# A change to a kernel

A Trainium2 kernel in raw Bass. Each change is traced through the code before it is run; then its result is given, and at the end why.

## The inputs

From the reference program:

~~~python
kernel_name = 'mk_flamingo_gated_d1_seqx_r4_5d6da5'
~~~

The reference program's inputs, by name, type and shape:

~~~text
x: float32 [4, 1024, 256]
ctx_1024: float32 [4, 154, 256]
g_xattn: float32 [1]
g_ffn: float32 [1]
L0_xattn_Wk: float32 [256, 256]
L0_xattn_Wv: float32 [256, 256]
L0_xattn_Wq: float32 [256, 256]
L0_xattn_Wo: float32 [256, 256]
L0_xattn_p_params: float32 [16, 9]
L0_ffn_gate_w: float32 [8, 256]
L0_ffn_correction_bias: float32 [8]
L0_ffn_Wg: float32 [8, 256, 128]
L0_ffn_Wu: float32 [8, 256, 128]
L0_ffn_Wd: float32 [8, 128, 256]
L0_ffn_Wg_s: float32 [256, 128]
L0_ffn_Wu_s: float32 [256, 128]
L0_ffn_Wd_s: float32 [128, 256]
~~~

## The kernel

This version passes the check below. Parts that the changes do not touch are left out, as marked.

~~~python
from contextlib import ExitStack
import concourse.bass as bass
import numpy as np
from concourse import mybir
F32 = mybir.dt.float32
F32R = mybir.dt.float32r
ALU = mybir.AluOpType
ACT = mybir.ActivationFunctionType
AX_X = mybir.AxisListType.X
P = 128
B, S, D = 4, 1024, 256
KL = 154
K1 = KL - P
KPAD = 160
H, HD = 16, 16
DIST = 4
E, I = 8, 128
NT = S // P
C = D // P
HALF = 512
NSTK = H // 2
PAIR = 2 * KL
SW = PAIR + 2 * DIST
NG = H // 4
SCALE = HD ** -0.5
EPS = 1e-5
NEG = -1e30
NE1 = E + 1
ROUTE_SCALE = 2.5
CONST = {}
_at = 0
for _name, _width in (("odd", 2), ("rot", 16), ("band0", P), ("band1", 32), ("causal1", 32), ("head", H),
                      ("mhalf", 4), ("eps", 4), ("strip", 4), ("ident", P), ("causal0", P), ("expert", E + 1),
                      ("lower4", 16), ("lower8", E * E)):
    CONST[_name] = (_at, _at + _width)
    _at += _width
NKEPT = CONST["ident"][0]
NCONST = _at
def constants():
    c = np.zeros((P, NCONST), np.float32)
    p = np.arange(P)[:, None]
    def put(name, value):
        lo, hi = CONST[name]
        c[:, lo:hi] = value
    put("ident", np.eye(P))
    put("odd", (p // HD) % 2 == np.arange(2)[None])
    r, j = np.divmod(np.arange(16)[None], 4)
    put("rot", (p - r) % 4 == j)
# ... lines 49 to 64 left out
def attention(nc, outer, ctx, x1, tg, t):
    def sb(name, shape, dt=F32, where=ctx):
        return where.enter_context(nc.sbuf_tensor(name, shape, dt))
    def sem(name):
        return outer.enter_context(nc.semaphore(name))
    TU = NT // 2
# ... lines 71 to 74 left out
    ex = sb("ex", [P, 2, 5, HALF], where=outer)
    raw = sb("raw", [P, NG, HALF], where=outer)
    dent = sb("dent", [P, H * HALF // P], where=outer)
    at = sb("at", [P, 2, HALF], where=outer)
    wqh, wql = sb("wqh", [P, C, D], F32R), sb("wql", [P, C, D], F32R)
    wk, wv = sb("wk", [P, C, NSTK, 96]), sb("wv", [P, C, D])
    xn = sb("xn", [P, TU, D])
    xth, xtl = sb("xth", [P, C, HALF], F32R), sb("xtl", [P, C, HALF], F32R)
    qh, ql = sb("qh", [P, C, HALF], F32R), sb("ql", [P, C, HALF], F32R)
    cst = sb("cst", [P, NKEPT])
    def con(name, p0=0, p1=P):
        lo, hi = CONST[name]
        return cst[p0:p1, lo:hi]
    rel = sb("rel", [P, 2 * DIST + 1])
    reld = sb("reld", [P, DIST])
    relm = sb("relm", [P, 2, DIST])
    relh, rell = sb("relh", [P, 2, DIST], F32R), sb("rell", [P, 2, DIST], F32R)
    idr, cmask = sb("idr", [P, P], F32R), sb("cmask", [P, P], F32R)
    ctxb = sb("ctxb", [P, C, KPAD])
    stats, mv = sb("stats", [P, TU, 6]), sb("mv", [P, TU, 2])
    veps, rstd = sb("veps", [P, TU]), sb("rstd", [P, TU])
    km = sb("km", [96, NSTK, SW], F32R)
    ks = sb("ks", [P, NSTK, PAIR], F32R)
    k2 = sb("k2", [P, NSTK, P], F32R)
    qs = sb("qs", [P, NSTK, S], F32R)
    vs = sb("vs", [P, D + 64])
    sx = sb("sx", [P, 2, NSTK, SW])
    relc, rotc, relr = sb("relc", [P, H, DIST]), sb("rotc", [P, H, 4, DIST]), sb("relr", [P, H, 4])
    d0, d1 = sb("d0", [P, H, P]), sb("d1", [P, H, 32])
    kp = d0[0:96, :, :].rearrange("p h k -> p (h k)")[:, 0:NSTK * KL].rearrange("p (s k) -> p s k", s=NSTK)
    tp = sb("tp", [P, H, 32])
    mx, nm = sb("mx", [P, NT, H]), sb("nm", [P, NT, 2 * H])
    mt = sb("mt", [2 * H, HALF], F32R)
    wq = raw[:, 0, :].rearrange("p (c d) -> p c d", c=C)
    den_d = nc.dram_tensor("den_d", (4, NG * HALF), F32).ap()
    rden_d = nc.dram_tensor("rden_d", (4, NG * HALF), F32).ap()
    W = [ctx.enter_context(nc.psum_tensor(f"work{i}", [P, HALF], F32)) for i in range(2)]
    SM = ctx.enter_context(nc.psum_tensor("smax", [P, 2, HALF], F32))
    STP = ctx.enter_context(nc.psum_tensor("sT", [P, 2, HALF], F32))
    ST = [STP[:, i, :] for i in range(2)]
    M_START = (SM, STP)
    OT = [ctx.enter_context(nc.psum_tensor(f"oT{i}", [P, HALF], F32)) for i in range(2)]
    x_in, w_in, c_in = [sem(f"x_in{i}") for i in range(B)], sem("w_in"), sem("ctx_in")
    kv_in, x_first = sem("wk_wv_wo_in"), sem("x_first_half_in")
    const_set, pool_set, wq_set, rel_set = sem("const_set"), sem("pool_set"), sem("wq_set"), sem("rel_set")
    rel_step = sem("rel_step")
    waited = sem("waited")
    g_set = sem("g_set")
    stat_s, mv_s, veps_s, rstd_s, xn_s = sem("stat"), sem("mv"), sem("veps"), sem("rstd"), sem("xn")
    xT_ps, xT_hi, work_free = sem("xT_ps"), sem("xT_hi"), sem("work_free")
    k_ps, kp_s, kh_s, kl_s, v_ps = sem("k_ps"), sem("kp"), sem("k_hi"), sem("k_lo"), sem("v_ps")
    q_ps, q_hi = sem("q_ps"), sem("q_hi")
    ks_in, k2_s, v_s = [sem(f"ks_in{g}") for g in range(NG)], sem("k2"), sem("v")
    qs_in, ms_in = [[sem(f"qs_in{h}{part}") for part in range(2)] for h in range(2)], sem("ms_in")
    sm_ps, sx_s, mx_s = sem("scores_ps"), sem("sx"), sem("mx")
    relc_s, d_s, sadd_s, sub_s = sem("relc"), sem("d"), sem("sadd"), sem("sub")
    sub0_s = sem("sub0")
    nmh_s, nm_s, mT_ps, mT_s = sem("nm_hi"), sem("nm"), sem("mT_ps"), sem("mT")
    st_ps, exp_s, pv_ps, raw_s = sem("sT_ps"), sem("exp"), sem("pv_ps"), sem("raw")
    shift_in, den_out, den_in, rden_s, rden_out, rden_in = sem("shift_in"), sem("den_out"), sem("den_in"), sem("rden"), sem("rden_out"), sem("rden_in")
    at_s, y_ps = sem("at"), sem("y_ps")
    NI = 20
    NW0, NWORK = 13, 18
    X_USE, V_USE, Q_USE, K_USE, M_USE, Y_USE = (0, 11), 2, (3, 13), 5, (8, 15), (9, 16)
    K_PARTS = (range(0, 3), range(3, 6), range(6, 8))
    K_STEP, K_READ = (12, 13, 14, 14, 15, 15, 16, 16), (15, 16, 17)
    M0, NM = 3, TU * NSTK // 2
    DIVIDE, TILE0 = ((13, 14), (12, 13)), (10, 11)
    def m_tile(h, p):
        return (0, 2, 1, 3)[p // NG] if h == 0 else TU + p // NG
    def m_stacks(p):
        s = 2 * (0, 2, 1, 3)[p % NG]
        return slice(s, s + 2)
    def body(unit, b, first=False, last=False):
        unit(b, 0, not first, not last)
        unit(b, 1, True, not last)
    def batches(eng, unit):
        body(unit, 0, first=True)
        with eng.Fori(0, B - 2) as k:
            body(unit, k + 1)
        body(unit, B - 1, last=True)
    def scores_done(eng):
        eng.wait_ge(st_ps, NI * 2 * B)
    def exp_done(eng):
        eng.wait_ge(exp_s, NI * 2 * B)
    def raw_done(eng):
        eng.wait_ge(raw_s, NG * 2 * B)
    def residual_done(eng):
        eng.wait_ge(work_free, NW0 + NWORK * B + Y_USE[0] + 2)
    def sync(sp, load_weights):
        for dst, src in ((cst[:], t["cst"][:, 0:NKEPT]), (raw[:, 1, 0:2 * P], t["cst"][:, NKEPT:NKEPT + 2 * P])):
            sp.dma_start(dst, src).then_inc(w_in, 16)
        sp.dma_start(x1[:, 0:TU, :], t["x"][0][:, 0:TU, :]).then_inc(x_first, 16)
        for dst, src in ((raw[:, 0, :], t["wq"].rearrange("p c d -> p (c d)")), (rel[:], t["rel"]), (gates[:], t["gates"])):
            sp.dma_start(dst, src).then_inc(w_in, 16)
        sp.dma_start(ctxb[:], t["ctx"][0]).then_inc(c_in, 16)
        sp.dma_start(wk[:], t["wk"]).then_inc(kv_in, 16)
        sp.dma_start(wv[:], t["wv"]).then_inc(kv_in, 16)
        sp.dma_start(x1[:, TU:NT, :], t["x"][0][:, TU:NT, :]).then_inc(x_in[0], 16)
        sp.dma_start(wo[:], t["wo"]).then_inc(kv_in, 16)
        sp.wait_ge(kv_in, 3 * 16)
        for i in range(1, B):
            sp.dma_start(x1[:, i * NT:(i + 1) * NT, :], t["x"][i]).then_inc(x_in[i], 16)
        def q_stack(h, part):
            n = slice(h * HALF, (h + 1) * HALF)
            for r, src in enumerate((qh, ql, qh)):
                for i in (2 * part, 2 * part + 1):
                    sp.dma_start(qs[32 * r:32 * r + 32, i::4, n].bitcast(F32),
                                 src[32 * i:32 * i + 32, :, :].bitcast(F32)).then_inc(qs_in[h][part], 16)
        def k_stack(g):
            sp.dma_start(ks[0:96, 2 * g:2 * g + 2, :].bitcast(F32), km[:, 2 * g:2 * g + 2, 0:PAIR].bitcast(F32))\
                .then_inc(ks_in[g], 16)
        def m_stack(b, h):
            q0 = HALF // 2 if h == 0 else 0
            sp.wait_ge(mT_s, 2 * b + h + 1)
            sp.dma_start(qs[96:128, :, h * HALF + q0:(h + 1) * HALF].bitcast(F32),
                         mt[:, q0:HALF].unsqueeze(1).broadcast_to([32, NSTK, HALF - q0]).bitcast(F32)).then_inc(ms_in, 16)
        def divisors(u):
            sp.wait_ge(raw_s, NG * (u + 1))
            sp.dma_start(den_d.rearrange("j (g n) -> j g n", g=NG), raw[HD::32, :, :]).then_inc(den_out, 16)
            sp.wait_ge(den_out, 16 * (u + 1))
            sp.dma_start(dent[:], den_d.rearrange("j (p n) -> (j p) n", p=32)).then_inc(den_in, 16)
            for j in range(4):
                sp.dma_start(raw[32 * j + HD:32 * j + 32, 0:2, :], raw[32 * j:32 * j + HD, 2:4, :]).then_inc(shift_in, 16)
            sp.wait_ge(rden_s, u + 1)
            sp.dma_start(rden_d.rearrange("j (p n) -> (j p) n", p=32), dent[:]).then_inc(rden_out, 16)
            sp.wait_ge(rden_out, 16 * (u + 1))
            for j in range(4):
                for k in range(2):
                    sp.dma_start(at[32 * j + HD * k:32 * j + HD * (k + 1), :, :].rearrange("p g n -> p (g n)"),
                                 rden_d[j:j + 1, 2 * k * HALF:2 * (k + 1) * HALF].broadcast_to([HD, 2 * HALF]))\
                        .then_inc(rden_in, 16)
        def unit(b, h, carry, ahead):
            u = 2 * b + h
            if h == 0 and ahead:
# ... lines 210 to 234 left out
            elif ahead:
                m_stack(b + 1, 0)
                sp.wait_ge(st_ps, NI * (u + 1))
                k_stack(NG - 1)
        sp.wait_ge(work_free, 4)
        for part in range(2):
            q_stack(0, part)
        sp.wait_ge(kl_s, 2)
        for g in range(NG):
            k_stack(g)
        sp.wait_ge(work_free, 12)
        for part in range(2):
            q_stack(1, part)
        m_stack(0, 0)
        batches(sp, unit)
        divisors(2 * B - 1)
    def gpsimd(pool):
        nc.gpsimd.memset(va[:], 0.0).then_inc(pool_set, 1)
        nc.gpsimd.memset(vb[:], 0.0).then_inc(pool_set, 1)
        nc.gpsimd.memset(tp[:], 0.0).then_inc(pool_set, 1)
        nc.gpsimd.memset(k2[:].bitcast(F32), 0.0).then_inc(pool_set, 1)
        pool.wait_ge(w_in, 5 * 16)
        def rstd_of(u):
            pool.wait_ge(mv_s, TU * (u + 1))
            nc.gpsimd.tensor_tensor(veps[:], mv[:, :, 1], con("eps"), ALU.add).then_inc(veps_s, 1)
            pool.wait_ge(veps_s, u + 1)
            nc.gpsimd.tensor_tensor(rstd[:], veps[:], con("mhalf"), ALU.pow).then_inc(rstd_s, 1)
        def short_chunk(b):
            pool.wait_ge(kl_s, 2 * (b + 1))
            pool.nop().then_inc(waited, 1)
            for par in range(2):
                src = km[:, par::2, 0:PAIR].rearrange("p s (j k) -> p s j k", j=2)[:, :, :, P:KL]
                dst = k2[0:96, par::2, :].rearrange("p s (q k) -> p s q k", q=4)[:, :, 2 * par:2 * par + 2, 0:K1]
                nc.gpsimd.tensor_copy(dst, src).then_inc(k2_s, 1)
        def values(use):
            pool.wait_ge(work_free, use + 1)
            pool.nop().then_inc(waited, 1)
            nc.gpsimd.tensor_copy(va[:, :, 0:HD], vs[:, 0:D].rearrange("p (h d) -> p h d", h=H)).then_inc(v_s, 1)
            strip = con("strip").unsqueeze(1).unsqueeze(3).broadcast_to([P, NG, 4, HD])
            nc.gpsimd.tensor_tensor(vb[:, :, :, 0:HD], strip,
                                    vs[:, D:D + 64].rearrange("p (g d) -> p g d", g=NG).unsqueeze(2)
                                    .broadcast_to([P, NG, 4, HD]), ALU.mult).then_inc(v_s, 1)
        def near(b, start):
            for i, (dt, band, width) in enumerate(((d0, "band0", P), (d1, "band1", 32))):
                n = 6 * b + 3 * i
                pool.wait_ge(sx_s, 16 * b + 8 * (i + 1))
                if i == 0 and not start:
                    pool.wait_ge(sadd_s, 4 * b)
                if not (i == 0 and start):
                    pool.wait_ge(d_s, 3 * b + i)
                pool.nop().then_inc(waited, 1)
                src = sx[:, i, :, PAIR:SW].rearrange("p s (j d) -> p s j d", j=2)
                nc.gpsimd.tensor_copy(relc[:].rearrange("p (s j) d -> p s j d", j=2), src).then_inc(relc_s, 1)
                pool.wait_ge(relc_s, 2 * b + i + 1)
                rot = con("rot").rearrange("p (r d) -> p r d", r=4).unsqueeze(1).broadcast_to([P, H, 4, DIST])
                nc.gpsimd.tensor_tensor(rotc[:], relc[:].unsqueeze(2).broadcast_to([P, H, 4, DIST]), rot,
                                        ALU.mult).then_inc(rel_step, 1)
                pool.wait_ge(rel_step, n + 1)
                nc.gpsimd.tensor_tensor(rotc[:, :, :, 0:2], rotc[:, :, :, 0:2], rotc[:, :, :, 2:4],
                                        ALU.add).then_inc(rel_step, 1)
                pool.wait_ge(rel_step, n + 2)
                nc.gpsimd.tensor_tensor(relr[:], rotc[:, :, :, 0], rotc[:, :, :, 1], ALU.add).then_inc(rel_step, 1)
                pool.wait_ge(rel_step, n + 3)
                nc.gpsimd.tensor_tensor(
                    dt[:].rearrange("p h (a r) -> p h a r", r=4),
                    relr[:].unsqueeze(2).broadcast_to([P, H, width // 4, 4]),
                    con(band).rearrange("p (a r) -> p a r", r=4).unsqueeze(1).broadcast_to([P, H, width // 4, 4]),
                    ALU.mult).then_inc(d_s, 1)
                if i == 0:
                    pool.wait_ge(sadd_s, 4 * b + 2)
                    keys = sx[:, 0, :, 0:PAIR].rearrange("p s (j k) -> p s j k", j=2)[:, :, :, 0:P]
                    largest = mx[:, 0, :].rearrange("p (s j) -> p s j", j=2).unsqueeze(3).broadcast_to([P, NSTK, 2, P])
                    nc.gpsimd.tensor_tensor(keys, keys, largest, ALU.subtract).then_inc(sub0_s, 1)
            pool.wait_ge(d_s, 3 * b + 2)
            nc.gpsimd.tensor_tensor(d1[:], d1[:], con("causal1").unsqueeze(1).broadcast_to([P, H, 32]),
                                    ALU.add).then_inc(d_s, 1)
        def unit(b, h, carry, ahead):
            u = 2 * b + h
            if ahead:
                rstd_of(u + 2)
            if carry and h == 0:
                pool.wait_ge(pv_ps, NG * u)
                values(NW0 + NWORK * (b - 1) + V_USE)
            if h == 1 and ahead:
                near(b + 1, False)
                pool.wait_ge(st_ps, NI * (u + 1))
                short_chunk(b + 1)
        rstd_of(0)
        rstd_of(1)
        short_chunk(0)
        values(7)
        near(0, True)
        batches(pool, unit)
    def scalar(act):
        act.wait_ge(w_in, 5 * 16)
        nc.scalar.activation(tg[:], gates[:], ACT.Tanh).then_inc(g_set, 1)
        nc.scalar.copy(idr[:], raw[:, 1, 0:P]).then_inc(const_set, 1)
        nc.scalar.mul(wqh[:], wq, SCALE).then_inc(wq_set, 1)
        def constants_late():
            nc.scalar.copy(cmask[:], raw[:, 1, P:2 * P]).then_inc(const_set, 1)
            act.wait_ge(rel_set, 3)
            for r, src in enumerate((relh, relh, rell)):
                nc.scalar.copy(km[32 * r:32 * r + 32, :, PAIR:SW],
                               src[0:32, :, :].rearrange("p j d -> p (j d)").unsqueeze(1)
                               .broadcast_to([32, NSTK, 2 * DIST])).then_inc(const_set, 1)
        def selectors():
            act.wait_ge(pool_set, 4)
            for par in range(2):
                nc.scalar.copy(k2[96:128, par::2, :].rearrange("p s (q k) -> p s q k", q=4)
                               [:, :, 2 * par:2 * par + 2, 0:K1],
                               con("head", 96, 128).rearrange("p (s j) -> p s j", j=2)[:, par::2, :].unsqueeze(3)
                               .broadcast_to([32, NG, 2, K1])).then_inc(const_set, 1)
            nc.scalar.copy(ks[96:128, :, :].rearrange("p s (j k) -> p s j k", j=2),
                           con("head", 96, 128).rearrange("p (s j) -> p s j", j=2).unsqueeze(3)
                           .broadcast_to([32, NSTK, 2, KL])).then_inc(const_set, 1)
        def x_hi(u, use):
            for c in range(C):
                act.wait_ge(xT_ps, 2 * u + c + 1)
                nc.scalar.copy(xth[:, c, :], W[(use + c) % 2][:]).then_inc(xT_hi, 1)
        def k_hi(b, start):
            act.wait_ge(kp_s, 3 * (b + 1))
            if not start:
                act.wait_ge(sm_ps, 4 * NM * b)
                act.wait_ge(k2_s, 2 * b)
                for g in range(NG):
                    act.wait_ge(ks_in[g], 16 * b)
            for j in range(2):
                nc.scalar.mul(km[:, :, j * KL:(j + 1) * KL], kp, con("odd", 0, 96)[:, j:j + 1]).then_inc(kh_s, 1)
        def q_out(u, use, chunks=range(C)):
            for c in chunks:
                act.wait_ge(q_ps, 2 * u + c + 1)
                nc.scalar.copy(qh[:, c, :], W[(use + c) % 2][:]).then_inc(q_hi, 1)
        def near(b, p, bank=SM):
            for k in range(2):
                act.wait_ge(sm_ps, 4 * NM * b + 2 * p + k + 1)
                nc.scalar.copy(sx[:, m_tile(0, p), m_stacks(p).start + k, :], bank[:, k, 0:SW]).then_inc(sx_s, 1)
        def raw_out(u, g, start=False):
            act.wait_ge(pv_ps, NG * u + g + 1)
            if not start:
                act.wait_ge(at_s, 2 * (u - 1) + g % 2 + 1)
            nc.scalar.copy(raw[:, g, :], OT[g % 2][:]).then_inc(raw_s, 1)
        def unit(b, h, carry, ahead):
            u = 2 * b + h
            for i in range(NI):
                g = i // 5
                q0 = P if h == 0 and i % 5 == 4 else 0
                if i % 5 == 0 and not (h == 0 and not carry and g < 2):
                    act.wait_ge(pv_ps, NG * u + g - 1)
                act.wait_ge(st_ps, NI * u + i + 1)
                nc.scalar.activation(ex[:, g % 2, i % 5, q0:HALF], ST[i % 2][:, q0:HALF], ACT.Exp).then_inc(exp_s, 1)
                if i == 5 and carry:
                    raw_out(u - 1, 3, start=(h == 1 and isinstance(b, int) and b == 0))
                if i == 6 and ahead:
                    x_hi(u + 2, NW0 + X_USE[h])
# ... lines 389 to 417 left out
    def vector(dve):
        dve.wait_ge(pool_set, 4)
        nc.vector.memset(va[:, :, HD:HD + 1], 1.0)
        for j in range(4):
            last_one = nc.vector.memset(vb[32 * j:32 * j + K1, :, j, HD:HD + 1], 1.0)
        last_one.then_inc(pool_set, 1)
        def norm_stats(b, h):
            u = 2 * b + h
            for i in range(TU):
                nc.vector.bn_stats(stats[:, i, :], x1[:, b * NT + TU * h + i, :]).then_inc(stat_s, 1)
            dve.wait_ge(stat_s, TU * (u + 1))
            dve.nop().then_inc(waited, 1)
            for i in range(TU):
                nc.vector.bn_aggr(mv[:, i, :], stats[:, i, :]).then_inc(mv_s, 1)
        def normalised(b, h, tiles=range(TU), start=False):
            u = 2 * b + h
            dve.wait_ge(rstd_s, u + 1)
            if not start:
                dve.wait_ge(xT_ps, 2 * u)
            for i in tiles:
                nc.vector.tensor_scalar(xn[:, i, :], x1[:, b * NT + TU * h + i, :], mv[:, i, 0:1], rstd[:, i:i + 1],
                                        ALU.subtract, ALU.mult).then_inc(xn_s, 1)
        def x_lo(u, use):
            for c in range(C):
                dve.wait_ge(xT_hi, 2 * u + c + 1)
                nc.vector.tensor_tensor(xtl[:, c, :], W[(use + c) % 2][:], xth[:, c, :], ALU.subtract)\
                    .then_inc(work_free, 1)
        def q_lo(u, use, chunks=range(C)):
            for c in chunks:
                dve.wait_ge(q_hi, 2 * u + c + 1)
                nc.vector.tensor_tensor(ql[:, c, :], W[(use + c) % 2][:], qh[:, c, :], ALU.subtract)\
                    .then_inc(work_free, 1)
        def k_in(b, use, part):
            stk = K_PARTS[part]
            dve.wait_ge(k_ps, 3 * b + part + 1)
            nc.vector.tensor_scalar(kp[:, stk.start:stk.stop, :],
                                    W[use % 2][0:96, 0:len(stk) * KL].rearrange("p (s k) -> p s k", s=len(stk)),
                                    rel[0:96, 2 * DIST:], None, ALU.add).then_inc(kp_s, 1)
            dve.wait_ge(kp_s, 3 * b + part + 1)
            nc.vector.nop().then_inc(work_free, 1)
        def v_in(b, use, start):
            dve.wait_ge(v_ps, b + 1)
            if not start:
                dve.wait_ge(v_s, 2 * b)
            nc.vector.tensor_copy(vs[:], W[use % 2][:, 0:D + 64]).then_inc(work_free, 1)
        def k_lo(b):
            for j in range(2):
                lo = km[64:96, :, j * KL:(j + 1) * KL]
                dve.wait_ge(kh_s, 2 * b + j + 1)
                nc.vector.scalar_tensor_tensor(lo, kp[64:96, :, :], con("odd", 64, 96)[:, j:j + 1], lo,
                                               ALU.mult, ALU.subtract).then_inc(kl_s, 1)
        def maximum(b, h, p, bank=SM):
            for k in range(2):
                stk = m_stacks(p).start + k
                dve.wait_ge(sm_ps, 2 * NM * (2 * b + h) + 2 * p + k + 1)
                nc.vector.reduce_max(mx[:, m_tile(h, p), 2 * stk:2 * stk + 2],
                                     bank[:, k, 0:PAIR].rearrange("p (j k) -> p j k", j=2), AX_X).then_inc(mx_s, 1)
        def by_stack(ap):
            return ap.rearrange("p (s j) k -> p s j k", j=2)
        def over(ap, n):
            return ap.rearrange("p (s j) -> p s j", j=2).unsqueeze(3).broadcast_to([P, NSTK, 2, n])
        def tile0(b, part):
            keys = sx[:, 0, :, 0:PAIR].rearrange("p s (j k) -> p s j k", j=2)[:, :, :, 0:P]
            if part == 0:
                dve.wait_ge(d_s, 3 * b + 1)
                nc.vector.tensor_tensor(keys, keys, by_stack(d0[:]), ALU.add).then_inc(sadd_s, 1)
            else:
                dve.wait_ge(sadd_s, 4 * b + 1)
                nc.vector.reduce_max(mx[:, 0, :], keys, AX_X).then_inc(sadd_s, 1)
        def tile1(b, part):
            keys = sx[:, 1, :, 0:PAIR].rearrange("p s (j k) -> p s j k", j=2)
            if part == 0:
                dve.wait_ge(d_s, 3 * b + 3)
                nc.vector.tensor_tensor(keys[:, :, :, P - DIST:KL], keys[:, :, :, P - DIST:KL],
                                        by_stack(d1[:, :, 0:K1 + DIST]), ALU.add).then_inc(sadd_s, 1)
            elif part == 1:
                dve.wait_ge(sadd_s, 4 * b + 3)
                nc.vector.reduce_max(mx[:, 1, :], keys, AX_X).then_inc(sadd_s, 1)
            else:
                dve.wait_ge(sadd_s, 4 * b + 4)
                for half in (slice(0, NSTK // 2), slice(NSTK // 2, NSTK)):
                    nc.vector.tensor_tensor(keys[:, half, :, 0:P], keys[:, half, :, 0:P],
                                            over(mx[:, 1, :], P)[:, half], ALU.subtract).then_inc(sub_s, 1)
                    if half.start == 0:
                        nc.vector.tensor_tensor(by_stack(tp[:, :, 0:K1]), keys[:, :, :, P:KL], over(mx[:, 1, :], K1),
                                                ALU.subtract).then_inc(sub_s, 1)
        def minus_max(b, h, start=False):
            r = slice(2 if h == 0 else TU, TU * (h + 1))
            dve.wait_ge(mx_s, 48 * b + (16 if h == 0 else 48))
            if not start:
                dve.wait_ge(mT_ps, 2 * b + h)
            nc.vector.tensor_scalar(nm[:, r, 0:H].bitcast(F32R), mx[:, r, :], -1.0, None, ALU.mult).then_inc(nmh_s, 1)
            dve.wait_ge(nmh_s, 2 * b + h + 1)
            nc.vector.scalar_tensor_tensor(nm[:, r, H:2 * H], mx[:, r, :], -1.0, nm[:, r, 0:H],
                                           ALU.mult, ALU.subtract).then_inc(nm_s, 1)
        def max_out(b, h, use, start=False):
            u = 2 * b + h
            q0 = HALF // 2 if h == 0 else 0
            dve.wait_ge(mT_ps, u + 1)
            if not start:
                dve.wait_ge(ms_in, 16 * u)
            nc.vector.tensor_copy(mt[:, q0:HALF], W[use % 2][0:32, q0:HALF]).then_inc(mT_s, 1)
            dve.wait_ge(mT_s, u + 1)
            nc.vector.nop().then_inc(work_free, 1)
        def reciprocals(u):
            dve.wait_ge(den_in, 16 * (u + 1))
            nc.vector.reciprocal(dent[:], dent[:]).then_inc(rden_s, 1)
        def divide(u, groups=range(2)):
            dve.wait_ge(rden_in, 128 * (u + 1))
            dve.wait_ge(shift_in, 64 * (u + 1))
            for g in groups:
                nc.vector.tensor_tensor(at[:, g, :], raw[:, g, :], at[:, g, :], ALU.mult).then_inc(at_s, 1)
        def residual(b, h, pr, use):
            dve.wait_ge(y_ps, 2 * (2 * b + h) + pr + 1)
            tile = b * NT + TU * h + 2 * pr
            xs = x1[:, bass.ds(tile, 2), :]
            nc.vector.scalar_tensor_tensor(xs, W[use % 2][:].rearrange("p (t d) -> p t d", t=2), tg[:, 0:1], xs,
                                           ALU.mult, ALU.add).then_inc(work_free, 1)
        def unused(n, b, use):
            dve.wait_ge(work_free, NW0 + NWORK * b + use)
            dve.sem_inc(work_free, n)
# ... lines 539 to 594 left out
        for j in range(2):
            nc.vector.tensor_scalar(relm[:, j, :], reld[:], con("odd")[:, j:j + 1], None, ALU.mult)
            last_one = nc.vector.tensor_scalar(relh[:, j, :], reld[:], con("odd")[:, j:j + 1], None, ALU.mult)
        last_one.then_inc(rel_set, 1)
        dve.wait_ge(rel_set, 2)
        nc.vector.tensor_tensor(rell[:], relm[:], relh[:], ALU.subtract).then_inc(rel_set, 1)
# ... lines 601 to 627 left out
        def last_residual():
            unused(Y_USE[0], B, 0)
            for pr in range(2):
                residual(B - 1, 1, pr, NW0 + Y_USE[0] + pr)
        return lambda: reciprocals(2 * B - 1), lambda: divide(2 * B - 1), last_residual
    def tensor(pe):
# ... lines 634 to 637 left out
        def work(b, use):
            pe.wait_ge(work_free, NW0 + NWORK * b + use - 1)
            return W[(NW0 + use) % 2]
        START = NWORK - NW0
        def transposes(u, b, use, chunks=range(C)):
            for c in chunks:
                if not (isinstance(u, int) and u == 0):
                    pe.wait_ge(work_free, NW0 + NWORK * b + use + c - 1)
                w = W[(NW0 + use + c) % 2]
                pe.wait_ge(xn_s, TU * (u + 1))
                for j in range(TU):
                    last_one = nc.tensor.transpose(w[:, j * P:(j + 1) * P], xn[:, j, c * P:(c + 1) * P], ident)
                last_one.then_inc(xT_ps, 1)
        def keys(b, use_b, use, stacks=range(NSTK)):
            for s in stacks:
                part, k = s // 3, s % 3
                if k == 0:
                    pe.wait_ge(c_in, 16 * (b + 1))
                    pe.wait_ge(work_free, NW0 + NWORK * use_b + use + part - 1)
                for c in range(C):
                    last_one = nc.tensor.matmul(W[(NW0 + use + part) % 2][0:96, k * KL:(k + 1) * KL], wk[:, c, s, :],
                                                ctxb[:, c, 0:KL], start=(c == 0), stop=(c == C - 1))
                if s + 1 == K_PARTS[part].stop:
                    last_one.then_inc(k_ps, 1)
        def values_in(b, use_b, use, parts=range(5)):
            for part in parts:
                if part == 0:
                    pe.wait_ge(c_in, 16 * (b + 1))
                    pe.wait_ge(work_free, NW0 + NWORK * use_b + use - 1)
                w = W[(NW0 + use) % 2]
                j = part - 1
                for c in range(C):
                    if part == 0:
                        nc.tensor.matmul(w[:, 0:D], ctxb[:, c, 0:P], wv[:, c, :], start=(c == 0), stop=(c == C - 1))
                    else:
                        last_one = nc.tensor.matmul(w[32 * j:32 * j + 32, D:D + 64], ctxb[:, c, P:KPAD],
                                                    wv[:, c, :].rearrange("p (g j d) -> p g j d", g=NG, j=4)[:, :, j, :],
                                                    start=(c == 0), stop=(c == C - 1))
                if part == 4:
                    last_one.then_inc(v_ps, 1)
        def queries(use_b, x_use, use, pieces=range(4)):
            for m, c in (divmod(piece, C) for piece in pieces):
                if c == 0:
                    pe.wait_ge(work_free, NW0 + NWORK * use_b + x_use + 2)
                    pe.wait_ge(work_free, NW0 + NWORK * use_b + use + m - 1)
                w = W[(NW0 + use + m) % 2]
                for k, (wa, xa) in enumerate(((wql, xth), (wqh, xtl), (wqh, xth))):
                    last_one = nc.tensor.matmul(w[:], wa[:, c, m * P:(m + 1) * P], xa[:, c, :],
                                                start=(c == 0 and k == 0), stop=(c == C - 1 and k == 2))
                if c == C - 1:
                    last_one.then_inc(q_ps, 1)
        def max_scores(b, h, p, k):
            if p in (0, 2) and k == 0:
                pe.wait_ge(qs_in[h][p // 2], 16 * 6 * (b + 1))
            if h == 0 and p == 0 and k == 0:
                pe.wait_ge(kl_s, 2 * (b + 1))
            if h == 1:
                pe.wait_ge(mx_s, 48 * b + 15 + 2 * p + k)
            elif p == 0:
                pe.wait_ge(mx_s, 48 * b - 1 + k)
            elif p <= 4:
                pe.wait_ge(sx_s, 16 * b + 2 * p - 1 + k)
            elif p <= 8:
                pe.wait_ge(mx_s, 48 * b + 2 * p - 9 + k)
            elif p <= 12:
                pe.wait_ge(sx_s, 16 * b + 2 * p - 9 + k)
            else:
                pe.wait_ge(mx_s, 48 * b + 2 * p - 17 + k)
            stack_scores(m_tile(h, p), p, k, SM)
        def stack_scores(tile, p, k, bank):
            width = SW if tile < 2 else PAIR
            s = m_stacks(p).start + k
            last_one = nc.tensor.matmul(bank[:, k, 0:width], qs[0:96, s, tile * P:(tile + 1) * P], km[:, s, 0:width],
                                        start=True, stop=True)
            if tile == 0:
                last_one = nc.tensor.matmul(bank[:, k, 0:PAIR].rearrange("p (j k) -> p j k", j=2)[:, :, 0:P], idr[:],
                                            cmask[:].unsqueeze(1).broadcast_to([P, 2, P]), start=False, stop=True,
                                            skip_group_check=True)
            last_one.then_inc(sm_ps, 1)
        def max_T(b, h, use_b, use):
            w = work(use_b, use)
            pe.wait_ge(nm_s, 2 * b + h + 1)
            for j in range(2 - 2 * h, TU):
                last_one = nc.tensor.transpose(w[0:32, j * P:(j + 1) * P], nm[:, TU * h + j, :], ident)
            last_one.then_inc(mT_ps, 1)
        def score(b, h, step, start):
            u = 2 * b + h
            g, i = divmod(step, 5)
            if not (start and step < 2):
                pe.wait_ge(exp_s, NI * u + step - 1)
            if step == 0:
                pe.wait_ge(ms_in, 16 * (u + 1))
            if h == 0:
                if step == 0:
# ... lines 732 to 742 left out
            if i < 4:
                s, j = divmod(4 * g + i, 2)
                if h == 0:
                    for k in range(2):
                        nc.tensor.transpose(out[:, k * P:(k + 1) * P], sx[:, k, s, j * KL:j * KL + P], ident)
                last_one = nc.tensor.matmul(out[:, q0:HALF], ks[:, s, j * KL:j * KL + P], qs[:, s, q], start=True,
                                            stop=True)
            else:
                if h == 0:
                    nc.tensor.transpose(out[:, P:2 * P], tp[:, 4 * g:4 * g + 4, :].rearrange("p h k -> p (h k)"), ident)
                for k in range(2):
                    last_one = nc.tensor.matmul(out[:, q0:HALF], k2[:, 2 * g + k, :], qs[:, 2 * g + k, q],
                                                start=(k == 0), stop=(k == 1))
            last_one.then_inc(st_ps, 1)
        def values(b, h, g, i, start=False):
            u = 2 * b + h
            short = i // 2
            if i % 2 == 0:
                pe.wait_ge(exp_s, NI * u + 5 * g + 4 + short)
            if i == 0:
                if not (start and g < 2):
                    pe.wait_ge(raw_s, NG * u + g - 1)
                if h == 0 and g == 0:
                    pe.wait_ge(v_s, 2 * (b + 1))
            q0 = P if h == 0 and short else 0
            for j in (2 * (i % 2), 2 * (i % 2) + 1):
                e = ex[:, g % 2, 4 if short else j, q0:HALF]
                v = vb[:, g, j, :] if short else va[:, 4 * g + j, :]
                last_one = nc.tensor.matmul(OT[g % 2][32 * j:32 * j + 32, q0:HALF], v, e, start=not short, stop=bool(short))
            if i == 3:
                last_one.then_inc(pv_ps, 1)
        def project(b, h, pr, use_b, use):
            pe.wait_ge(at_s, 2 * (2 * b + h + 1))
            w = work(use_b, use)
            for k in range(2):
                j = 2 * pr + k
                for g in range(2):
                    last_one = nc.tensor.matmul(w[:, k * D:(k + 1) * D], at[:, g, j * P:(j + 1) * P], wo[:, g, :],
                                                start=(g == 0), stop=(g == 1))
            last_one.then_inc(y_ps, 1)
        def unit(b, h, carry, ahead):
            u = 2 * b + h
            start = h == 0 and not carry
            for i in range(NI):
# ... lines 787 to 796 left out
                if i in (5, 6) and ahead:
                    transposes(u + 2, b, X_USE[h], (i - 5,))
                if i in (7, 8) and ahead and h == 0:
                    values_in(b + 1, b, V_USE, ((0, 1), (2, 3, 4))[i - 7])
                if i in (9, 10, 11, 12) and ahead:
                    queries(b, X_USE[h], Q_USE[h], (i - 9,))
                if ahead and h == 0:
                    keys(b + 1, b, K_USE, [s for s in range(NSTK) if K_STEP[s] == i])
                if i == 19:
                    if h == 0 or ahead:
                        max_T(b + h, 1 - h, b, M_USE[h])
                    if carry:
                        for pr in range(2):
                            project(b - 1 + h, 1 - h, pr, b, Y_USE[h] + pr)
        transposes(0, -1, START)
        queries(-1, START, START + 2)
        pe.wait_ge(kv_in, 3 * 16)
        keys(0, -1, START + 4)
        values_in(0, -1, START + 7)
        transposes(1, -1, START + 8)
        pe.wait_ge(pool_set, 5)
        pe.wait_ge(const_set, 5)
        for p in range(NM):
            if p == NM // 2:
                queries(-1, START + 8, START + 10)
            if p in (0, 2):
                pe.wait_ge(qs_in[0][p // 2], 16 * 6)
            if p == 0:
                pe.wait_ge(kl_s, 2)
            for k in range(2):
                if 2 <= p < 6:
                    pe.wait_ge(sx_s, 2 * p - 3 + k)
                elif 6 <= p < 10:
                    pe.wait_ge(mx_s, 2 * p - 11 + k)
                elif 10 <= p < 14:
                    pe.wait_ge(sx_s, 2 * p - 11 + k)
                elif p >= 14:
                    pe.wait_ge(mx_s, 2 * p - 19 + k)
                stack_scores(m_tile(0, p), p, k, M_START[p % 2])
        max_T(0, 0, -1, START + 12)
        pe.wait_ge(const_set, 8)
        batches(pe, unit)
        for i in range(4):
            values(B - 1, 1, NG - 1, i)
        def finish():
            for pr in range(2):
                project(B - 1, 1, pr, B, Y_USE[0] + pr)
        return finish
    return sync, gpsimd, scalar, vector, tensor, scores_done, exp_done, raw_done, residual_done
def experts(nc, ctx, x1, tg, t, out, attend):
    (attend_sync, attend_gpsimd, attend_scalar, attend_vector, attend_tensor, scores_done, exp_done, raw_done,
     residual_done) = attend
    def sb(name, shape, dt=F32):
        return ctx.enter_context(nc.sbuf_tensor(name, shape, dt))
    def sem(name):
        return ctx.enter_context(nc.semaphore(name))
    TB = HALF // P
    NBLK = B * S // HALF
    NR = 2 * E + 1
    XW = 2 * C * I + D
    wx = sb("wx", [P, NE1, XW])
    cst = sb("cst2", [P, NCONST])
    def con(name, p0=0, p1=P):
        lo, hi = CONST[name]
        return cst[p0:p1, lo:hi]
# ... lines 862 to 884 left out
    R = 3
    sg = sb("sg", [P, R, HALF])
    hh, hl = sb("hh", [P, R, HALF], F32R), sb("hl", [P, R, HALF], F32R)
    def bank(name):
        return ctx.enter_context(nc.psum_tensor(name, [P, HALF], F32))
    PY = [bank("py0"), bank("py1")]
    PG = [bank("pg0"), bank("pg1")]
    PM, PC = bank("pm"), bank("pc")
    PU = [bank("pu0"), bank("pu1")]
    w_in, c_in = [sem(f"wx_in{e}") for e in range(NE1)], sem("const_in")
    w_hi, w_lo, gst_s, tab_s = sem("wx_hi"), sem("wx_lo"), sem("router_set"), sem("tables_set")
    stat_s, mv_s, veps_s, rstd_s, xn_s = sem("stat_b"), sem("mv_b"), sem("veps_b"), sem("rstd_b"), sem("xn_b")
    t_ps, t_hi, misc_free = sem("xT_ps_b"), sem("xT_hi_b"), sem("misc_free")
    gl_ps, lgT_s, lg_ps, sc_s = sem("router_ps"), sem("router_out"), sem("logits_ps"), sem("scores_set")
# ... lines 899 to 904 left out
    RG = 2
    PER = 2 * NE1
    NROUTE = 20
    LAST = NBLK // 2 - 1
    def turns(eng, item):
        item(0, 0, False)
        item(0, 1, False)
        with eng.Fori(0, LAST) as k:
            for i in range(2, PER + 2):
                item(k, i, False)
        for i in range(2, PER):
            item(LAST, i, True)
    def place(k, i, last):
        return 2 * k + i // NE1, i % NE1, not (last and i >= NE1)
    @block.sync
    def _(sp):
        def load_weights():
            for dst, src in ((cst[:], t["cst"]), (bias[:], t["bias"]), (gw[:], t["gw"])):
                sp.dma_start(dst, src).then_inc(c_in, 16)
            for e in range(NE1):
                sp.dma_start(wx[:, e, :], t["wx"][:, e, :]).then_inc(w_in[e], 16)
        attend_sync(sp, load_weights)
        with sp.Fori(0, NBLK) as n:
            sp.wait_ge(fin_s, 2 * (n + 1))
            sp.nop().then_inc(waited, 1)
            sp.dma_start(out[n], x1[:, bass.ds(n * TB, TB), :]).then_inc(out_s, 16)
        sp.wait_ge(out_s, 16 * NBLK)
    @block.gpsimd
    def _(pool):
        attend_gpsimd(pool)
        scores_done(pool)
        nc.gpsimd.memset(gst[:].bitcast(F32), 0.0).then_inc(gst_s, 1)
        nc.gpsimd.memset(cwc[:], 1.0).then_inc(gst_s, 1)
        pool.sem_inc(hl_done, R)
        pool.wait_ge(c_in, 3 * 16)
        def rstd_of(n):
            pool.wait_ge(mv_s, TB * (n + 1))
            nc.gpsimd.tensor_tensor(veps[:], mv[:, :, 1], con("eps"), ALU.add).then_inc(veps_s, 1)
            pool.wait_ge(veps_s, n + 1)
            nc.gpsimd.tensor_tensor(rstd[:], veps[:], con("mhalf"), ALU.pow).then_inc(rstd_s, 1)
        def hidden_lo(k, i):
            m = PER * k + i
            pool.wait_ge(hh_s, m + 1)
            pool.wait_ge(hid_free, m + 1)
            nc.gpsimd.tensor_tensor(hl[:, i % R, :], sg[:, i % R, :], hh[:, i % R, :], ALU.subtract).then_inc(hl_done, 1)
        def item(k, i, last):
            n, e, ahead = place(k, i, last)
            hidden_lo(k, i)
            if not last and e == NE1 - 1:
                rstd_of(n + 2)
# ... lines 955 to 958 left out
    def _(act):
# ... lines 960 to 966 left out
        def x_hi(n, slot, chunks=range(C)):
            if not (isinstance(n, int) and n == 0):
                act.wait_ge(gu_ps, 1 + NE1 * (n - 1))
            for c in chunks:
                act.wait_ge(t_ps, 2 * n + c + 1)
                nc.scalar.copy(xh[:, slot, c, :], PM[:]).then_inc(t_hi, 1)
        def scores(n):
            act.wait_ge(lg_ps, n + 1)
            act.wait_ge(route, NROUTE * n)
            nc.scalar.activation(sc[:], PM[:, 0:TB * E].rearrange("p (t e) -> p t e", t=TB), ACT.Sigmoid)\
                .then_inc(sc_s, 1)
        def silu(k, i):
            m = PER * k + i
            act.wait_ge(gu_ps, 1 + m + 1)
            act.wait_ge(hl_done, m + 1)
            nc.scalar.activation(sg[:, i % R, :], PG[i % RG][:], ACT.Silu).then_inc(sg_s, 1)
        def hidden_hi(k, i):
            m = PER * k + i
            act.wait_ge(h_done, m + R + 1)
            act.wait_ge(hid_free, m + 1)
            nc.scalar.copy(hh[:, i % R, :], sg[:, i % R, :]).then_inc(hh_s, 1)
        def item(k, i, last):
            n, e, ahead = place(k, i, last)
            if not (last and i == PER - 1):
                silu(k, i + 1)
            hidden_hi(k, i)
            if ahead and e in (1, 2):
                x_hi(n + 1, (i // NE1 + 1) % 2, (e - 1,))
            if ahead and e == 4:
                scores(n + 1)
# ... lines 997 to 1006 left out
    def _(dve):
# ... lines 1008 to 1018 left out
        def norm_stats(n):
            for i in range(TB):
                nc.vector.bn_stats(stats[:, i, :], x1[:, n * TB + i, :]).then_inc(stat_s, 1)
            dve.wait_ge(stat_s, TB * (n + 1))
            dve.nop().then_inc(waited, 1)
            for i in range(TB):
                nc.vector.bn_aggr(mv[:, i, :], stats[:, i, :]).then_inc(mv_s, 1)
        def normalised(n):
            dve.wait_ge(rstd_s, n + 1)
            dve.wait_ge(t_ps, 2 * n)
            for i in range(TB):
                nc.vector.tensor_scalar(xn[:, i, :], x1[:, n * TB + i, :], mv[:, i, 0:1], rstd[:, i:i + 1],
                                        ALU.subtract, ALU.mult).then_inc(xn_s, 1)
        def x_lo(n, slot, chunks=range(C)):
            for c in chunks:
                dve.wait_ge(t_hi, 2 * n + c + 1)
                nc.vector.tensor_tensor(xl[:, slot, c, :], PM[:], xh[:, slot, c, :], ALU.subtract).then_inc(misc_free, 1)
        def router_out(n):
            dve.wait_ge(gl_ps, n + 1)
            dve.wait_ge(lg_ps, n)
            nc.vector.tensor_copy(lgT[:], PM[0:2 * E, :]).then_inc(misc_free, 1)
        def routing(n, part):
            at = [0 if part == 0 else 8]
            def step(ins):
                ins.then_inc(route, 1)
                at[0] += 1
                dve.wait_ge(route, NROUTE * n + at[0])
            def along(ap, axis, shape):
                return ap.unsqueeze(axis).broadcast_to(shape)
            def lower(k):
                return con(f"lower{k}").rearrange("p (a b) -> p a b", a=k).unsqueeze(1).broadcast_to([P, TB, k, k])
            tt = nc.vector.tensor_tensor
            if part == 0:
# ... lines 1052 to 1078 left out
        def weights_in(n, slot):
            dve.wait_ge(ct_ps, n + 1)
            if not (isinstance(n, int) and n == 0):
                dve.wait_ge(cb_ps, 1 + NE1 * (n - 1))
            nc.vector.tensor_copy(cwt[:, slot, :], PM[0:NR, :]).then_inc(misc_free, 1)
        def product(k, i):
            m = PER * k + i
            dve.wait_ge(sg_s, m + 1)
            nc.vector.tensor_tensor(sg[:, i % R, :], PU[i % RG][:], sg[:, i % R, :], ALU.mult).then_inc(gu_free, 1)
            dve.wait_ge(gu_free, m + RG + 1)
            dve.wait_ge(cb_ps, 1 + m + 1)
            dve.wait_ge(hl_done, m + 1)
            nc.vector.tensor_tensor(sg[:, i % R, :], PC[:], sg[:, i % R, :], ALU.mult).then_inc(h_done, 1)
        def residual(n):
            for pr in range(2):
                if pr == 0:
                    dve.wait_ge(y_ps, n + 1)
                else:
                    dve.wait_ge(hid_free, NE1 * (n + 1) + R)
                xs = x1[:, bass.ds(n * TB + 2 * pr, 2), :]
                nc.vector.scalar_tensor_tensor(xs, PY[pr][:].rearrange("p (t d) -> p t d", t=2), tg[:, 1:2], xs,
                                               ALU.mult, ALU.add).then_inc(fin_s, 1)
# ... lines 1101 to 1138 left out
        residual(NBLK - 1)
    @block.tensor
    def _(pe):
        attend_finish = attend_tensor(pe)
# ... lines 1143 to 1146 left out
        pe.wait_ge(tab_s, 3)
        ident = con("ident")
        pe.wait_ge(gst_s, 3)
        def split3(a, b):
            return ((a[0], b[1]), (a[1], b[0]), (a[0], b[0]))
        def transposes(n, chunks=range(C)):
            for c in chunks:
                pe.wait_ge(misc_free, 4 * n + c + 1)
                if c == 0:
                    pe.wait_ge(xn_s, TB * (n + 1))
                for j in range(TB):
                    last = nc.tensor.transpose(PM[:, j * P:(j + 1) * P], xn[:, j, c * P:(c + 1) * P], ident)
                last.then_inc(t_ps, 1)
        def router(n, slot):
            pe.wait_ge(misc_free, 4 * n + 3)
            for c in range(C):
                for k, xa in enumerate((xl, xh)):
                    last = nc.tensor.matmul(PM[:], gst[:, c, :], xa[:, slot, c, :], start=(c == 0 and k == 0),
                                            stop=(c == C - 1 and k == 1))
            last.then_inc(gl_ps, 1)
        def logits(n):
            pe.wait_ge(misc_free, 4 * n + 4)
            for j in range(TB):
                last = nc.tensor.matmul(PM[:, j * E:(j + 1) * E], lgT[:, j * P:(j + 1) * P],
                                        con("expert", 0, 2 * E)[:, 0:E], start=True, stop=True)
            last.then_inc(lg_ps, 1)
        def weights_T(n):
            pe.wait_ge(sc_s, n + 1)
            pe.wait_ge(route, NROUTE * (n + 1))
            for j in range(TB):
                last = nc.tensor.transpose(PM[0:NR, j * P:(j + 1) * P], cwc[:, j, :], ident)
            last.then_inc(ct_ps, 1)
        def gate_up(k, i):
# ... lines 1180 to 1183 left out
            for o, out_ in ((0, PG[i % RG]), (C * I, PU[i % RG])):
                first = True
                for c in range(C):
                    w = slice(o + c * I, o + (c + 1) * I)
                    for wa, xa in split3((wxh, wxl), (xh, xl)):
                        last = nc.tensor.matmul(out_[:], wa[:, e, w], xa[:, u, c, :], start=first,
                                                stop=(c == C - 1 and wa is wxh and xa is xh))
                        first = False
            last.then_inc(gu_ps, 1)
        def weight(k, i):
            m = PER * k + i
            u, e = divmod(i % PER, NE1)
            pe.wait_ge(h_done, m + R)
            if e == 0:
                pe.wait_ge(misc_free, 4 * (2 * k + i // NE1 + 1) + 1)
            nc.tensor.matmul(PC[:], selr[:, e, :], cwt[:, u, :], start=True, stop=True).then_inc(cb_ps, 1)
        def down(k, i):
            m = PER * k + i
# ... lines 1202 to 1243 left out
def program(nc, t, out):
    with ExitStack() as outer:
        x1 = outer.enter_context(nc.sbuf_tensor("x1", [P, B * NT, D], F32))
        tg = outer.enter_context(nc.sbuf_tensor("tg", [P, 2], F32))
        with ExitStack() as ctx:
            attend = attention(nc, outer, ctx, x1, tg, t)
        experts(nc, outer, x1, tg, t, out, attend)
def kernel(x, ctx_1024, g_xattn, g_ffn, L0_xattn_Wk, L0_xattn_Wv, L0_xattn_Wq, L0_xattn_Wo, L0_xattn_p_params,
# ... lines 1252 to 1255 left out
    def rows(w):
        return w.reshape(C, P, -1).transpose(1, 0, 2)
# ... lines 1258 to 1262 left out
    for at, many, one in ((0, L0_ffn_Wg, L0_ffn_Wg_s), (C * I, L0_ffn_Wu, L0_ffn_Wu_s)):
# ... lines 1264 to 1268 left out
    arrays = {
# ... lines 1270 to 1272 left out
        "rel": np.tile(np.asarray(L0_xattn_p_params), (P // HD, 1)),
        "gates": np.tile(np.concatenate([np.asarray(g_xattn), np.asarray(g_ffn)])[None], (P, 1)),
        "wq": rows(np.asarray(L0_xattn_Wq).T),
        "wk": np.tile(rows(np.asarray(L0_xattn_Wk).T).reshape(P, C, NSTK, 1, 32), (1, 1, 1, 3, 1))
# ... lines 1277 to 1279 left out
        "bias": np.tile(np.asarray(L0_ffn_correction_bias)[None], (P, 1)),
# ... lines 1281 to 1285 left out
    t = {name[3:]: nc.dram_tensor(name, a.shape, F32, kind="ExternalInput").ap() for name, a in arrays.items()}
    t["x"] = t["x"].rearrange("(b t p) d -> b p t d", b=B, p=P)
    out = nc.dram_tensor("out", (B * S, D), F32, kind="ExternalOutput").ap()
# ... lines 1289 to 1292 left out
~~~

## The check

Each version is built for the chip and then run in the instruction-level simulator with its race detector on. The run must end, and the outputs must be finite and agree with the reference within bounds. A version can fail by a data race, a semaphore race, a deadlock, NaN or inf, wrong values, a read of memory that it has not written, or a refusal by the build. The simulator fills memory that was never written with NaN and refuses most reads of bytes that still belong to an earlier tile.

## Change 1, to the kernel above

~~~diff
--- before.py
+++ after.py
@@ -93,7 +93,7 @@
     ctxb = sb("ctxb", [P, C, KPAD])
     stats, mv = sb("stats", [P, TU, 6]), sb("mv", [P, TU, 2])
     veps, rstd = sb("veps", [P, TU]), sb("rstd", [P, TU])
-    km = sb("km", [96, NSTK, SW], F32R)
+    km = sb("km", [P, NSTK, SW], F32R)
     ks = sb("ks", [P, NSTK, PAIR], F32R)
     k2 = sb("k2", [P, NSTK, P], F32R)
     qs = sb("qs", [P, NSTK, S], F32R)
@@ -116,6 +116,7 @@
     OT = [ctx.enter_context(nc.psum_tensor(f"oT{i}", [P, HALF], F32)) for i in range(2)]
     x_in, w_in, c_in = [sem(f"x_in{i}") for i in range(B)], sem("w_in"), sem("ctx_in")
     kv_in, x_first = sem("wk_wv_wo_in"), sem("x_first_half_in")
+    zero_set = sem("zero_set")
     const_set, pool_set, wq_set, rel_set = sem("const_set"), sem("pool_set"), sem("wq_set"), sem("rel_set")
     rel_step = sem("rel_step")
     waited = sem("waited")
@@ -182,9 +183,11 @@
                     sp.dma_start(qs[32 * r:32 * r + 32, i::4, n].bitcast(F32),
                                  src[32 * i:32 * i + 32, :, :].bitcast(F32)).then_inc(qs_in[h][part], 16)
         def k_stack(g):
-            sp.dma_start(ks[0:96, 2 * g:2 * g + 2, :].bitcast(F32), km[:, 2 * g:2 * g + 2, 0:PAIR].bitcast(F32))\
+            sp.dma_start(ks[0:96, 2 * g:2 * g + 2, :].bitcast(F32), km[0:96, 2 * g:2 * g + 2, 0:PAIR].bitcast(F32))\
                 .then_inc(ks_in[g], 16)
         def m_stack(b, h):
+            if isinstance(b, int) and b == 0 and h == 0:
+                sp.wait_ge(zero_set, 2)
             q0 = HALF // 2 if h == 0 else 0
             sp.wait_ge(mT_s, 2 * b + h + 1)
             sp.dma_start(qs[96:128, :, h * HALF + q0:(h + 1) * HALF].bitcast(F32),
@@ -253,7 +256,10 @@
         nc.gpsimd.memset(vb[:], 0.0).then_inc(pool_set, 1)
         nc.gpsimd.memset(tp[:], 0.0).then_inc(pool_set, 1)
         nc.gpsimd.memset(k2[:].bitcast(F32), 0.0).then_inc(pool_set, 1)
+        pool.wait_ge(pool_set, 4)
+        nc.gpsimd.memset(km[96:128, :, :].bitcast(F32), 0.0).then_inc(zero_set, 1)
         pool.wait_ge(w_in, 5 * 16)
+        pool.wait_ge(zero_set, 1)
         def rstd_of(u):
             pool.wait_ge(mv_s, TU * (u + 1))
             nc.gpsimd.tensor_tensor(veps[:], mv[:, :, 1], con("eps"), ALU.add).then_inc(veps_s, 1)
@@ -263,7 +269,7 @@
             pool.wait_ge(kl_s, 2 * (b + 1))
             pool.nop().then_inc(waited, 1)
             for par in range(2):
-                src = km[:, par::2, 0:PAIR].rearrange("p s (j k) -> p s j k", j=2)[:, :, :, P:KL]
+                src = km[0:96, par::2, 0:PAIR].rearrange("p s (j k) -> p s j k", j=2)[:, :, :, P:KL]
                 dst = k2[0:96, par::2, :].rearrange("p s (q k) -> p s q k", q=4)[:, :, 2 * par:2 * par + 2, 0:K1]
                 nc.gpsimd.tensor_copy(dst, src).then_inc(k2_s, 1)
         def values(use):
@@ -320,6 +326,9 @@
                 pool.wait_ge(st_ps, NI * (u + 1))
                 short_chunk(b + 1)
         rstd_of(0)
+        pool.wait_ge(rstd_s, 1)
+        nc.gpsimd.memset(qs[96:128, :, :].bitcast(F32), 0.0).then_inc(zero_set, 1)
+        pool.wait_ge(zero_set, 2)
         rstd_of(1)
         short_chunk(0)
         values(7)
@@ -359,7 +368,7 @@
                 for g in range(NG):
                     act.wait_ge(ks_in[g], 16 * b)
             for j in range(2):
-                nc.scalar.mul(km[:, :, j * KL:(j + 1) * KL], kp, con("odd", 0, 96)[:, j:j + 1]).then_inc(kh_s, 1)
+                nc.scalar.mul(km[0:96, :, j * KL:(j + 1) * KL], kp, con("odd", 0, 96)[:, j:j + 1]).then_inc(kh_s, 1)
         def q_out(u, use, chunks=range(C)):
             for c in chunks:
                 act.wait_ge(q_ps, 2 * u + c + 1)
@@ -707,7 +716,7 @@
         def stack_scores(tile, p, k, bank):
             width = SW if tile < 2 else PAIR
             s = m_stacks(p).start + k
-            last_one = nc.tensor.matmul(bank[:, k, 0:width], qs[0:96, s, tile * P:(tile + 1) * P], km[:, s, 0:width],
+            last_one = nc.tensor.matmul(bank[:, k, 0:width], qs[:, s, tile * P:(tile + 1) * P], km[:, s, 0:width],
                                         start=True, stop=True)
             if tile == 0:
                 last_one = nc.tensor.matmul(bank[:, k, 0:PAIR].rearrange("p (j k) -> p j k", j=2)[:, :, 0:P], idr[:],
@@ -815,6 +824,7 @@
         values_in(0, -1, START + 7)
         transposes(1, -1, START + 8)
         pe.wait_ge(pool_set, 5)
+        pe.wait_ge(zero_set, 2)
         pe.wait_ge(const_set, 5)
         for p in range(NM):
             if p == NM // 2:
~~~

### Trace

1. The diff, in order.
- `km` grows from 96 to 128 partitions; the free shape [NSTK, SW] stays.
- New semaphore `zero_set`.
- `k_stack` reads `km[0:96]` instead of `km[:]`.
- `m_stack(0, 0)` waits `zero_set` 2.
- Pool waits `pool_set` 4, then zeroes `km[96:128]` (`zero_set` 1) and waits for that.
- `short_chunk` reads `km[0:96]`.
- After `rstd_of(0)`, Pool waits `rstd_s` 1, zeroes `qs[96:128]` (`zero_set` 2) and waits for that.
- `k_hi` writes `km[0:96]`.
- `stack_scores` contracts over 128 partitions of `qs` and `km`.
- PE waits `zero_set` 2 before the startup scores.

2. Shapes. NSTK = 8, SW = 308 + 8 = 316. `kp` has 96 partitions and the `k_hi` output is now 96, so they match. `k_stack` is 96 to 96. `short_chunk` is `k2[0:96]` from `km[0:96]`. `constants_late` writes `km[32 * r:32 * r + 32]` for r = 0..2 only, and `k_lo` writes `km[64:96]`; both stay in range. The free bytes per partition of `km` do not change, so only the partition count grows. No printed use of an unrestricted `km[:]` remains except the matmul.

3. Operand legality. The matmul has lhsT `qs[:, s, 128 columns]` and rhs `km[:, s, 0:316]`, both 128 partitions from partition 0, both F32R. Output is 316 fp32 = 1264 bytes, under one 2 KiB bank. The memsets are SBUF on Pool, 32 partitions from 96, through the same F32 bitcast that `k2` uses. These are legal forms.

4. First writer of each new byte. `km[96:128]`, all 316 columns: the Pool memset. Does anything overwrite it later? The printed writers stop at partition 96. `qs[96:128]`, all 1024 columns of 8 stacks: the Pool memset; later `m_stack` writes columns 256:512 (h=0) or 512:1024 (h=1). `q_stack` writes 32r..32r+31, r up to 2, hence 0:96. PE waits `zero_set` 2. Since Pool waits for value 1 before it can issue the second memset, value 2 covers both. No NaN is left in the new rows.

5. Arithmetic. The added term is sum over 32 rows of `qs[96:128]` times zero. Once `m_stack` has run, those rows hold the hi and lo parts of minus the maximum, which must be finite. `nm` for h=0 is tiles 2 and 3, for h=1 tiles 4..7. `max_out` copies columns 256:512 or 0:512, exactly the transposed ones, so no stale or unwritten column reaches `mt`. Columns 0:256 of `qs[96:128]` stay zero. The product is 0 every time and the scores keep their values.

6. Does `m_stack` now race with the score reads (write after read)?
- Startup: 16 values of p read tiles 0..3. `m_stack(0, 0)` writes tiles 2 and 3 after `mT_s` 1, which needs `mT_ps` 1 from `max_T(0, 0)`, issued after all startup scores; the Trainium skill's TensorE page states matmuls complete in program order.
- h=1 of batch b: tiles 4..7. `minus_max` waits `mx_s` 48b + 48, which counts every h=1 maximum, each behind its own `sm_ps`. So `m_stack(b, 1)` follows all those reads.
- h=0 of batch b+1: `minus_max` waits only `mx_s` 48(b+1) + 16, i.e. the 8 p of tiles 2 and 3 (two each). Reads of tiles 0 and 1 are not counted there, but `m_stack(·, 0)` starts at column 256, so these bytes are disjoint. Closed.

7. Read after write from an earlier `m_stack`: this is the new access that used to be avoided by `qs[0:96]`.
- In unit (b,0), u = 2b, `score` step 0 waits `ms_in` 16(2b + 1). In unit (b,1) it waits 16(2b + 2).
- Scores for (b+1, 0) read tiles 0..3, of which tiles 2 and 3 were last written by `m_stack(b, 0)`, increment 2b + 1. `max_T(b+1, 0)` sits at i == 19 of unit (b,1). The placement of `max_scores` in `unit` is left out, but `max_scores(b+1, 0, 0, 0)` waits `kl_s` 2(b + 2), behind `kh_s`, behind `kp_s` 3(b + 2), i.e. after `keys(b+1)`, issued in unit (b,0) at i = 12..16. PE had passed `ms_in` 16(2b + 1) at step 0 of that unit. Closed without the hidden line.
- Scores for (b, 1), b at least 1, read tiles 4..7, last written by `m_stack(b-1, 1)`, increment 2b. They wait `qs_in[1]` 96(b + 1), fed by queries of unit (b-1,1), i = 9..12, behind its step 0 wait of 16·2b. Closed.
- Can one DMA's partial count fill another's in `ms_in`? `max_out` for u waits `ms_in` 16u before it writes `mt`, and `m_stack` u waits for that write, so only one is in flight.

8. In-flight `m_stack(b, 1)` beside reads of tiles 0..3, and `m_stack(b+1, 0)` beside reads of tiles 4..7: columns 512:1024 against 0:512, then 256:512 against 512:1024. Disjoint bytes in each stack.

9. Memset against `m_stack(0, 0)`: sync waits `zero_set` 2 first, and later `m_stack` calls are on the same queue behind it. The `isinstance` guard is met by the literal call `m_stack(0, 0)`; in the loop `b + 1` is at least 1. Ordered.

10. Semaphores. `zero_set` is raised only by Pool: 1, then a wait, then 2. No two unordered increments can meet a wait. `pool_set` 4: the four Pool memsets; the fifth increment comes from VectorE only after its own wait for 4. It cannot stand in for one of them. `rstd_s` 1: the second increment is issued by Pool later. None is ambiguous.

11. Deadlock. `zero_set` 2 needs `w_in` 80, `mv_s` 4, `rstd_s` 1. `w_in` and `x_first` are loads without a wait in front; `mv_s` comes from VectorE statistics of the first half, whose startup calls are partly left out. The old `rstd_of(0)` needed the same. PE reaches its new wait after `transposes(1, -1, START + 8)`, which needs `xn_s` 8, hence `rstd_s` 2, hence Pool already past both memsets' issue. The sync wait sits before a wait on `mT_s` 1, which VectorE supplies only after `mT_ps` 1 from PE, behind PE's wait for `zero_set` 2, anyway. No cycle.

12. Experts' buffers reuse the attention space. Their release through `scores_done` counts `st_ps` 160, behind all max scores in PE order; the memsets are behind PE's own wait on `zero_set`. The widened rows are covered by this as the old rows were. The weight-load placement is in left-out lines and is not judged.

13. Weighing. No fault found on any printed line. The riskiest new access is PE reading `qs[96:128]` while `m_stack` rewrites those rows; it is closed by `pe.wait_ge(ms_in, 16 * (u + 1))` on one side and `sp.wait_ge(mT_s, 2 * b + h + 1)` on the other. The forecast is a pass.

Verdict before the run: it passes the check (chance of passing: 90 in 100).

### Result

The version passed the check. It also gave the right result on a Trainium2 chip.

## Why change 1 passed

A near version failed with a data race:

~~~text
RaceCondition: Serialization hazard (Pool instruction with Q7 core 6 writing SBUF partitions 96-111 then Pool instruction with Q7 core 0 writing SBUF partitions 96-111): the earlier instruction is Pool instruction #8 and engine Pool is only synchronized with Pool instructions through #4 when the current instruction issues; two Q7 cores both reading, or both writing, the same 16 SBUF partitions at the same time can corrupt data and hang the Pool engine (seen on trn2 hardware). Make the Pool engine wait for the earlier instruction's completion before it issues the current one.
Earlier instruction:
[cut]
~~~

From that version to this one:

~~~diff
--- before.py
+++ after.py
@@ -257,6 +257,8 @@
         nc.gpsimd.memset(tp[:], 0.0).then_inc(pool_set, 1)
         nc.gpsimd.memset(k2[:].bitcast(F32), 0.0).then_inc(pool_set, 1)
+        pool.wait_ge(pool_set, 4)
         nc.gpsimd.memset(km[96:128, :, :].bitcast(F32), 0.0).then_inc(zero_set, 1)
         pool.wait_ge(w_in, 5 * 16)
+        pool.wait_ge(zero_set, 1)
         def rstd_of(u):
             pool.wait_ge(mv_s, TU * (u + 1))
@@ -325,5 +327,7 @@
                 short_chunk(b + 1)
         rstd_of(0)
+        pool.wait_ge(rstd_s, 1)
         nc.gpsimd.memset(qs[96:128, :, :].bitcast(F32), 0.0).then_inc(zero_set, 1)
+        pool.wait_ge(zero_set, 2)
         rstd_of(1)
         short_chunk(0)
~~~

The easiest place to break was Pool following Pool. By the settled rule, a Pool instruction's Q7 cores are counted from the operand's start partition. `memset(km[96:128...])` therefore puts core 0 on partitions 96 to 111, while the full-height `memset(k2[:]...)` before it puts core 6 there. The Trainium skill's GPSIMD page adds that consecutive Pool instructions are no barrier between cores. `pool.wait_ge(pool_set, 4)` makes all four full memsets complete first.

The near version lacks that wait. Its message names core 6 writing, then core 0 writing, partitions 96-111. The earlier one is Pool instruction #8, with synchronization only through #4. The pair is likely the `k2` and `km` memsets; the printed message does not name them.

The other three added waits guard the same change of map:
- `pool.wait_ge(zero_set, 1)` stands before the `veps` add, which starts at partition 0.
- `pool.wait_ge(rstd_s, 1)` lets the full-height `pow` write finish before the `qs[96:128]` memset.
- `pool.wait_ge(zero_set, 2)` holds the next `rstd_of(1)`.

The zero rows leave the scores unchanged, and PE's `pe.wait_ge(zero_set, 2)` covers their first read.

The trace in hindsight. The forecast was right. Step 7 settled the new PE reads of `qs[96:128]` against `m_stack`, with step 6 for the opposite order; the recounts hold (48 `mx_s` per batch, 16 plus 32; `ms_in` 16(2b + 1); `st_ps` 160).

The risk shown by the near version was not traced. Steps 4 and 10 use the Pool waits only for semaphore counting, and step 3 calls the memsets from partition 96 legal without mapping them to Q7 cores.

Step 11 leans on partly left-out VectorE startup calls, and step 12 leaves the weight-load placement unjudged. The passing run shows no deadlock and no race there.

To carry over. When a change adds a Pool instruction whose operand starts at a partition other than 0, map its Q7 cores from that start and check that Pool waits for completion between it and each neighbouring Pool instruction that puts another core on the same 16 partitions, before and after.
